# A change to a kernel

A Trainium2 kernel in raw Bass. Each change is traced through the code before it is run; then its result is given, and at the end why.

## The kernel

This version passes the check below. Parts that the changes do not touch are left out, as marked.

~~~python
from contextlib import ExitStack
import numpy as np
import concourse.bass as bass
from concourse import mybir
from concourse.alu_op_type import AluOpType as ALU
BATCHES, TOKENS, D = 16, 512, 512
P = 128
TT = TOKENS // P
FT = D // P
KT = 4 * FT
PAIRS = KT // 2
SLOTS = 4
# ... lines 13 to 19 stand in the diff
ORDER += [("h", f) for f in range(FT)]
# ... lines 21 to 27 stand in the diff
    x_v = x.rearrange("b (p t) d -> b p t d", t=TT)
    out_v = out.rearrange("b (p t) d -> b p t d", t=TT)
    stats_dram = nc.dram_tensor("token_stats", (2, P, 2 * TT), f32, kind="Internal").ap()
    with ExitStack() as ctx:
        def sb(name, shape, dt=f32):
            return ctx.enter_context(nc.sbuf_tensor(name, shape, dt))
        def sem(name):
            return ctx.enter_context(nc.semaphore(name))
# ... lines 36 to 38 left out
        xc = sb("xc", [P, FT, TOKENS])
        stats_bc = sb("stats_bc", [P, P, 2, TT])
        r_sb = sb("r_sb", [P, TT, D])
        cat_hi = sb("cat_hi", [P, SLOTS, 2, TOKENS], f32r)
        with ExitStack() as before:
            v_ring = before.enter_context(nc.sbuf_tensor("v_ring", [P, SLOTS, 2, TOKENS], f32))
        cat_lo = sb("cat_lo", [P, SLOTS, 2, TOKENS], f32r)
        with ExitStack() as prologue:
# ... lines 47 to 72 stand in the diff
        row_ids = sb("row_ids", [P, BATCHES * 2 * TT], i32)
        path_now = sb("path_now", [P, TT], i32)
        class_now = sb("class_now", [P, TT], i32)
        w_tmp = sb("w_tmp", [P, 4])
        minus_half = sb("minus_half", [P, TT])
        eps_col = sb("eps_col", [P, TT])
# ... lines 79 to 88 left out
        yrs = sb("yrs", [P, TT])
        fst = sb("fst", [P, TT, 6])
# ... lines 91 to 96 stand in the diff
        def part(name, *dims):
            at, n = small_at[name]
            v = small_sb[:, at:at + n]
# ... lines 100 to 110 stand in the diff
        last_ps = [made_ps[:, 0, :], made_ps[:, 1, :], o_ps[:, 0, :], o_ps[:, 1, :]]
        small_in = sem("small_in")
        rows_bc_in = sem("rows_bc_in")
# ... lines 114 to 119 stand in the diff
        act_used = sem("act_used")
        half_ready = sem("half_ready")
        cols_cleared = sem("cols_cleared")
        mix_max = sem("mix_max")
# ... lines 124 to 129 stand in the diff
        tables_ready = sem("tables_ready")
        cols_ready = sem("cols_ready")
        class_summed = sem("class_summed")
        class_bias_ready = sem("class_bias_ready")
        net_silu = sem("net_silu")
        net_stats = sem("net_stats")
        net_ve = sem("net_ve")
        net_rs = sem("net_rs")
# ... lines 138 to 143 stand in the diff
        x_in = sem("x_in")
        xT_in = sem("xT_in")
# ... lines 146 to 166 left out
        x_lo_done = sem("x_lo_done")
        centred = sem("centred")
# ... lines 169 to 192 left out
        biased = sem("biased")
        hid_done = sem("hid_done")
# ... lines 195 to 198 left out
        def wait(eng, s, value):
            if not isinstance(value, int) or value > 0:
                eng.wait_ge(s, value)
        tiles = []
        def add(tensor, row, rows=P):
# ... lines 204 to 222 stand in the diff
            eng.wait_ge(stage_in[n % STAGE], 16 * (n // STAGE + 1))
        def released(eng, n):
            if n in PE_TILES:
                eng.wait_ge(pe_used, count(PE_TILES, n))
            if n in ACT_TILES:
                eng.wait_ge(act_used, count(ACT_TILES, n))
# ... lines 229 to 234 left out
        def _(sp):
            def load_x(b):
                wait(sp, ymul, TT * b)
                sp.dma_start(x_sb[:, :, :], x_v[b]).then_inc(x_in, 16)
            def load_ids(b):
                wait(sp, onehot_ready, b)
                wait(sp, scaled_ready, b)
                sp.dma_start(ids_sb[:, :], ids[b]).then_inc(ids_in, 16)
            def load_xT(b):
                wait(sp, v_done, FT * b)
                sp.dma_start(xc[:, :, :].rearrange("q f j -> q (f j)"), xT[b]).then_inc(xT_in, 16)
            def spread_stats(b):
                sp.wait_ge(x_packed, 4 * (b + 1))
# ... lines 248 to 254 stand in the diff
                                 stats_dram[v].rearrange("p m -> (p m)").partition_broadcast(64)
                                 ).then_inc(stats_in[v], 16)
            def store(b, t):
                sp.wait_ge(added[t], 16 * (b + 1))
                sp.dma_start(out_v[b][:, t, :], r_sb[:, t, :]).then_inc(stored[t], 16)
            def stage_load(n):
                src, rows_in_tile = tiles[n]
                if n >= STAGE:
# ... lines 263 to 283 stand in the diff
            def chunk(b, first=False, last=False):
                if not (first or last):
                    load_x(b + 1)
                    load_ids(b + 1)
                    load_xT(b + 1)
                if not first:
# ... lines 290 to 295 stand in the diff
            chunk(0, first=True)
            chunk(1)
            with sp.Fori(0, BATCHES - 3) as i:
# ... lines 299 to 306 left out
        def _(pool):
# ... lines 308 to 358 left out
            def gather_class(b, t):
                pool.wait_ge(ymul, TT * b + t + 1)
                pool.nop(nofuse=True)
                pool.indirect_dma_start(pw_rows[:, t, 0:D], None, cp[:, :],
                                        bass.IndirectOffsetOnAxis(ap=class_now[:, t:t + 1], axis=0)
                                        ).then_inc(class_rows_in[t], 16)
            def y_rstd(b, t):
                rstd(yaggr, TT * b + t + 1, yve, yve_done, yrs, yrs_done, ymv, slice(t, t + 1), TT * b + t + 1)
            def out_rstd(b, t):
                rstd(faggr, TT * b + t + 1, fve, fve_done, frs, frs_done, fmv, slice(t, t + 1), TT * b + t + 1)
            def add_x(b, t):
                pool.wait_ge(out_ready, TT * b + t + 1)
                pool.nop(nofuse=True)
                pool.dma_start(r_sb[:, t, :], x_v[b][:, t, :], accum_op=ALU.add).then_inc(added[t], 16)
            def sum_low(k):
                pool.wait_ge(sum_hi_done, k + 1)
                pool.tensor_tensor(w1_lo[:, k, :], w_sum[k % 2], w1_hi[:, k, :].bitcast(f32),
# ... lines 376 to 410 stand in the diff
                    gather(b + 1, 0)
                    gather(b + 1, 1)
# ... lines 413 to 447 left out
            for t in range(TT):
                out_rstd(BATCHES - 1, t)
# ... lines 450 to 475 stand in the diff
                wait(act, used, 6 * (b - 1) + 5 + i)
                act.activation(cat_hi[:, slot(i), :, :], xc[:, 2 * i:2 * i + 2, :], ACT.Copy).then_inc(x_hi_done, 1)
            def ts_high(b, j):
                act.wait_ge(v_done, FT * b + j + 1)
                act.activation(cat_hi[:, slot(TS0 + j), :, :], v_ring[:, slot(TS0 + j), :, :], ACT.Copy).then_inc(ts_hi_done, 1)
# ... lines 481 to 484 left out
            def y_hat(b, t):
                act.wait_ge(yscaled, TT * b + t + 1)
                act.wait_ge(yrs_done, TT * b + t + 1)
                act.activation(y_sb[:, t, :], y_sb[:, t, :], ACT.Copy, scale=yrs[:, t:t + 1]).then_inc(yhat_done, 1)
            def hidden(b, h):
                act.wait_ge(hid_done, FT * b + h + 1)
                wait(act, second_done, TT * b)
                act.activation(z_sb[:, h, :], hid_ps[:, h, :], ACT.Silu,
                               bias=batch_bias[:, h, bass.ds(b, 1)]).then_inc(z_done, 1)
            def hidden_high(b, i):
                act.wait_ge(z_done, FT * b + 2 * i + 2)
                act.activation(hid_hi[:, 2 * i:2 * i + 2, :], z_sb[:, 2 * i:2 * i + 2, :], ACT.Copy).then_inc(hid_hi_done, 1)
# ... lines 497 to 543 stand in the diff
                hidden_high(b - 1, 1)
                y_hat(b, 0)
# ... lines 546 to 571 left out
        def _(dve):
            def link(ins):
                links[0] += 1
                ins.then_inc(dve_chain, 1)
                dve.wait_ge(dve_chain, links[0])
# ... lines 577 to 583 left out
            def x_low(b, i):
                dve.wait_ge(x_hi_done, 2 * b + i + 1)
                dve.tensor_tensor(cat_lo[:, slot(i), :, :], xc[:, 2 * i:2 * i + 2, :],
                                  cat_hi[:, slot(i), :, :].bitcast(f32), ALU.subtract).then_inc(x_lo_done, 1)
            def stats_here(b):
                if isinstance(b, int) and b == 0:
                    dve.wait_ge(first_stats_in, 32)
                else:
                    for v in range(2):
                        dve.wait_ge(stats_in[v], 16 * b)
            def centre(b):
                dve.wait_ge(x_lo_done, 2 * (b + 1))
# ... lines 596 to 606 stand in the diff
                stats_here(b)
                wait(dve, filled, 6 * (b - 1) + FT)
                dve.scalar_tensor_tensor(scaled[:, :].rearrange("q (t p) -> q t p", t=TT),
                                         ids_sb[:, :].rearrange("q (t p) -> q t p", t=TT), cls_val[:, 0:1],
                                         stats_bc[:, :, 1, :].rearrange("q p t -> q t p"),
# ... lines 612 to 619 stand in the diff
                    dve.wait_ge(used, 6 * b + j - 1)
                dve.tensor_tensor(v_ring[:, slot(TS0 + j), :, :], made_ps[:, :, :],
                                  xc[:, j:j + 1, :].to_broadcast([P, 2, TOKENS]), ALU.mult).then_inc(v_done, 1)
            def ts_low(b, j):
                dve.wait_ge(ts_hi_done, FT * b + j + 1)
                dve.tensor_tensor(cat_lo[:, slot(TS0 + j), :, :], v_ring[:, slot(TS0 + j), :, :],
                                  cat_hi[:, slot(TS0 + j), :, :].bitcast(f32), ALU.subtract).then_inc(ts_lo_done, 1)
            def h_low(b, i):
                dve.wait_ge(h_hi_done, 2 * b + i + 1)
                dve.tensor_tensor(cat_lo[:, slot(H0 + i), :, :], made_ps[:, :, :],
                                  cat_hi[:, slot(H0 + i), :, :].bitcast(f32), ALU.subtract).then_inc(h_lo_done, 1)
            def y_mul(b, t):
                dve.wait_ge(rows_in[t], 16 * (b + 1))
                dve.wait_ge(xrs_done, b + 1)
                wait(dve, filled, 6 * b)
                dve.scalar_tensor_tensor(y_sb[:, t, :], x_sb[:, t, :], xmv[:, t, 0:1], pw_rows[:, t, 0:D],
                                         ALU.subtract, ALU.mult).then_inc(ymul, 1)
# ... lines 637 to 646 left out
            def y_norm(b, t):
                n = TT * b + t + 1
                dve.wait_ge(yaggr, n)
                dve.wait_ge(class_rows_in[t], 16 * (b + 1))
                dve.scalar_tensor_tensor(y_sb[:, t, :], y_sb[:, t, :], ymv[:, t, 0:1], pw_rows[:, t, 0:D],
                                         ALU.subtract, ALU.mult).then_inc(yscaled, 1)
# ... lines 653 to 676 left out
            def last_sum(t):
# ... lines 678 to 682 left out
                dve.scalar_tensor_tensor(r_sb[:, t, :], o_sb[:, t % 2, :], frs[:, t:t + 1], x_sb[:, t, :],
                                         ALU.mult, ALU.add).then_inc(out_ready, 1)
            def out_sum(b, t):
# ... lines 686 to 688 left out
                wait(dve, stored[t], 16 * b)
# ... lines 690 to 702 stand in the diff
                dve.scalar_tensor_tensor(w1_lo[:, i, :], stage[n % STAGE], w_mix[:, j:j + 1],
                                         w1_hi[:, i, :].bitcast(f32), ALU.mult, ALU.subtract).then_inc(dve_used, 1)
            def w2_low(k):
                n = W2[k]
                dve.wait_ge(act_used, count(ACT_TILES, n))
# ... lines 708 to 723 left out
            def class_rows():
                dve.wait_ge(class_summed, 1)
                link(dve.tensor_copy(class_bias[:, :], o_ps[:, 1, :]))
                dve.tensor_tensor(class_bias[AGAIN:AGAIN + 32, :], o_ps[AGAIN:AGAIN + 32, 1, :],
                                  class_bias[AGAIN:AGAIN + 32, :].bitcast(f32),
                                  ALU.subtract).then_inc(class_bias_ready, 1)
# ... lines 730 to 754 stand in the diff
                    dve.tensor_scalar(batch_bias[:, h, :], o_ps[:, 0, h * BATCHES:(h + 1) * BATCHES],
                                      ib1_cols[:, h:h + 1], None, ALU.add).then_inc(batch_bias_ready, 1)
# ... lines 757 to 759 left out
            dve.tensor_scalar(w_tmp[:, 0:1], w_tmp[:, 1:2], -1.0, None, ALU.mult).then_inc(mix_max, 1)
            dve.wait_ge(mix_exp, 1)
            link(dve.reduce_sum(w_tmp[:, 2:3], w_mix, AX.X))
            link(dve.reciprocal(w_tmp[:, 3:4], w_tmp[:, 2:3]))
# ... lines 764 to 837 stand in the diff
                ts_low(b, 0)
# ... lines 839 to 895 left out
        def _(pe):
# ... lines 897 to 908 left out
            def class_sum(i):
                if i == 0:
                    pe.wait_ge(cols_ready, 9)
                pe.wait_ge(dve_used, count(DVE_TILES, MOD[i]))
                pe.matmul(o_ps[:, 1, :], class_cols[:, i, :], w1_hi[:, FT + i, :], start=(i == 0), stop=False)
                ins = pe.matmul(o_ps[:, 1, :], class_cols[:, i, :], w1_lo[:, FT + i, :], start=False, stop=(i == MODS - 1))
                if i == MODS - 1:
# ... lines 916 to 944 stand in the diff
                    wait(pe, h_lo_done, 2 * b)
                    pe.wait_ge(scaled_ready, b + 1)
                    if isinstance(b, int) and b == 0:
                        pe.wait_ge(tables_ready, 1)
# ... lines 949 to 954 left out
            def fill_h(b, i):
# ... lines 956 to 960 left out
                for half in range(2):
                    f = 2 * i + half
# ... lines 963 to 977 stand in the diff
                elif n < H0:
                    pe.wait_ge(ts_lo_done, FT * b + n - TS0 + 1)
            def pair(b, n):
# ... lines 981 to 987 left out
            def first_pair(b):
                pair_ready(b, 0)
                pe.wait_ge(onehot_ready, b + 1)
                for h in range(FT):
# ... lines 992 to 994 left out
                    ins = first_part(1, h)
                ins.then_inc(used, 1)
            def x_pairs():
                for k in range(FT):
                    pe.wait_ge(sum_lo_done, k + 1)
                    pe.wait_ge(x_lo_done, k // 2 + 1)
                    for h in range(FT):
# ... lines 1002 to 1007 stand in the diff
                for h in range(FT):
                    ins = first_part(2 * n + half, h)
                if half:
                    ins.then_inc(used, 1)
            def last_pairs(b, h):
                if h == 0:
                    pe.wait_ge(h_lo_done, 2 * b + 1)
                first_part(KT - 4, h)
                first_part(KT - 3, h)
# ... lines 1017 to 1026 stand in the diff
                for k in range(FT):
                    pe.matmul(acc, hid_hi[:, k, cols], w2_hi[:, k, :], start=(k == 0), stop=False)
                    pe.matmul(acc, hid_lo[:, k, cols], w2_hi[:, k, :], start=False, stop=False)
                    ins = pe.matmul(acc, hid_hi[:, k, cols], w2_lo[:, k, :], start=False, stop=(k == FT - 1))
                ins.then_inc(second_done, 1)
            def last_second(k):
                pe.wait_ge(last_lo_done, k + 1)
                for t in range(TT):
# ... lines 1035 to 1038 left out
                    cols = slice(t * P, (t + 1) * P)
                    pe.matmul(last_ps[t], hid_hi[:, k, cols], w2_hi[:, k, :], start=(k == 0), stop=False)
                    pe.matmul(last_ps[t], hid_lo[:, k, cols], w2_hi[:, k, :], start=False, stop=False)
                    ins = pe.matmul(last_ps[t], hid_hi[:, k, cols], w2_lo[:, k, :], start=False, stop=(k == FT - 1))
                    if k == FT - 1:
# ... lines 1044 to 1083 stand in the diff
                fill(b, 2)
                pair(b, 2)
# ... lines 1086 to 1111 left out
_NETS = ["mem", "noi", "res"]
def kernel(**inputs):
# ... lines 1114 to 1117 left out
    def put(name, a):
        a = np.ascontiguousarray(a)
        arrays[name] = a
        return nc.dram_tensor(name, a.shape, mybir.dt.from_np(a.dtype), kind="ExternalInput").ap()
    def given(name):
        return np.asarray(inputs[name])
    def cond(name):
        return given("L0_cond_" + name)
# ... lines 1126 to 1129 left out
    def turned(tab):
        t = tab.T.reshape(FT, P, -1).transpose(1, 0, 2)
        return np.pad(t, ((0, 0), (0, 0), (0, 5 - t.shape[2]))).reshape(P, -1)
    def features_first(v):
        t = v.T
# ... lines 1135 to 1146 stand in the diff
        class_of=class_of,
        b1T=np.concatenate([cols(cond(n + "_b1")) for n in _NETS], axis=1),
# ... lines 1149 to 1160 stand in the diff
    args = dict(
        x=put("x", xs),
        xT=put("xT", xs.reshape(BATCHES, P, TT, FT, P).transpose(0, 4, 3, 2, 1).reshape(BATCHES, P, FT * TOKENS)),
        ids=put("ids", np.where((np.arange(P) % 32 < SCL)[:, None], by_column(cls), by_column(scl))),
        pid=put("pid", np.stack([pathway.reshape(BATCHES, P, TT), cls.reshape(BATCHES, P, TT)], axis=2)
# ... lines 1166 to 1174 stand in the diff
        int_W1=put("int_W1", cond("int_W1")), int_W2=put("int_W2", cond("int_W2")),
        out=nc.dram_tensor("out", (BATCHES, TOKENS, D), mybir.dt.float32, kind="ExternalOutput").ap(),
# ... lines 1177 to 1180 left out
~~~

## The check

Each version is built for the chip and then run in the instruction-level simulator with its race detector on. The run must end, and the outputs must be finite and agree with the reference within bounds. A version can fail by a data race, a semaphore race, a deadlock, NaN or inf, wrong values, a read of memory that it has not written, or a refusal by the build. The simulator fills memory that was never written with NaN and refuses most reads of bytes that still belong to an earlier tile.

## Change 1, to the kernel above

~~~diff
--- before.py
+++ after.py
@@ -13,7 +13,7 @@
 STAGE = 6
 EPS = 1e-5
 NETS = 3
-NB = NETS * BATCHES
+NR = NETS * 32
 ORDER = [("x", f) for f in range(FT)]
 for _f in range(FT):
     ORDER += [("t", _f), ("s", _f)]
@@ -21,7 +21,7 @@
 MODS = KT - FT
 TS0, H0 = 2, 6
 HI, LO, AGAIN, SCL = 0, 32, 64, 16
-def build(nc, x, xT, ids, pid, small, small_at, scales, rows, net_vecs, pw, cp, W1s, W2s, int_W1, int_W2, out):
+def build(nc, x, xT, ids, pid, small, small_at, tm_g, ms_g, rows, net_vecs, pw, cp, W1s, W2s, int_W1, int_W2, out):
     f32, f32r, i32 = mybir.dt.float32, mybir.dt.float32r, mybir.dt.int32
     ACT = mybir.ActivationFunctionType
     AX = mybir.AxisListType
@@ -47,26 +47,29 @@
             def scratch(name, shape, dt=f32):
                 return prologue.enter_context(nc.sbuf_tensor(name, shape, dt))
             class_cols = scratch("class_cols", [P, MODS, P], f32r)
-            net_h = scratch("net_h", [NB, D])
+            net_h = scratch("net_h", [NR, D])
             stage_more = scratch("stage_more", [P, 2, D])
-            net_hidT = scratch("net_hidT", [P, NETS * FT, NB])
-            mT = scratch("mT", [P, FT, NB])
+            net_hidT = scratch("net_hidT", [P, NETS * FT, 32])
+            mT = scratch("mT", [P, FT, NR])
         hid_hi = sb("hid_hi", [P, FT, TOKENS], f32r)
         with ExitStack() as before:
             z_sb = before.enter_context(nc.sbuf_tensor("z_sb", [P, FT, TOKENS], f32))
         hid_lo = sb("hid_lo", [P, FT, TOKENS], f32r)
         w1_hi = sb("w1_hi", [P, KT, D], f32r)
         w1_lo = sb("w1_lo", [P, KT, D], f32r)
+        with ExitStack() as before:
+            keep = before.enter_context(nc.sbuf_tensor("keep", [P, NETS * FT, D], f32))
         w2_hi = sb("w2_hi", [P, FT, D], f32r)
         w2_lo = sb("w2_lo", [P, FT, D], f32r)
+        o_sb = sb("o_sb", [P, 2, D])
+        rows_bc = sb("rows_bc", [P, 3, D])
         class_tab = sb("class_tab", [P, 2, D], f32r)
+        with ExitStack() as before:
+            net_b2 = before.enter_context(nc.sbuf_tensor("net_b2", [NR, D], f32))
         class_bias = sb("class_bias", [P, D], f32r)
         onehot = sb("onehot", [P, TOKENS], f32r)
         scaled = sb("scaled", [P, TOKENS], f32r)
         ids_sb = sb("ids_sb", [P, TOKENS], i32)
-        o_sb = sb("o_sb", [P, 2, D])
-        net_be = sb("net_be", [NB, D])
-        rows_bc = sb("rows_bc", [P, 3, D])
         b2_bc, g_bc, be_bc = [rows_bc[:, i, :] for i in range(3)]
         small_sb = sb("small_sb", [P, small.shape[1]])
         batch_bias = sb("batch_bias", [P, FT, BATCHES])
@@ -91,6 +94,7 @@
         fmv = sb("fmv", [P, TT, 2])
         fve = sb("fve", [P, TT])
         frs = sb("frs", [P, TT])
+        net_g = sb("net_g", [NR, D])
         nst = sb("nst", [P, 6])
         nmv = sb("nmv", [P, 2])
         nrs = sb("nrs", [P, 2])
@@ -100,11 +104,11 @@
             return v.rearrange("p (a b) -> p a b", b=dims[0]) if dims else v
         w_mix, ident, cls_val = part("aw"), part("identity"), part("class_of")
         b1_cols, ib1_cols = part("b1T"), part("ib1T")
-        sT, shifts = part("sT", BATCHES), part("shifts", 5)
-        stage = [r_sb[:, i, :] for i in range(TT)] + [stage_more[:, 0, :], stage_more[:, 1, :]]
+        sT, shifts, fold = part("sT", BATCHES), part("shifts", 5), part("fold")
+        stage = [r_sb[:, 0, :], r_sb[:, 1, :], stage_more[:, 0, :], stage_more[:, 1, :], r_sb[:, 2, :], r_sb[:, 3, :]]
         w_sum = [y_sb[:, 0, :], y_sb[:, 1, :]]
         tab_raw = y_sb[:, 2:4, :]
-        net_rows = [o_sb[0:NB, 0, :], o_sb[0:NB, 1, :], net_be[:, :]]
+        net_be = rows_bc[0:NR, 2, :]
         hid_ps = ctx.enter_context(nc.psum_tensor("hid_ps", [P, FT, D], f32))
         made_ps = ctx.enter_context(nc.psum_tensor("made_ps", [P, 2, TOKENS], f32))
         o_ps = ctx.enter_context(nc.psum_tensor("o_ps", [P, 2, D], f32))
@@ -114,6 +118,8 @@
         row_ids_in = sem("row_ids_in")
         net_rows_in = sem("net_rows_in")
         table_in = sem("table_in")
+        tab_cleared = sem("tab_cleared")
+        sum_in = [sem(f"sum_in{k}") for k in range(FT)]
         stage_in = [sem(f"stage_in{i}") for i in range(STAGE)]
         pe_used = sem("pe_used")
         dve_used = sem("dve_used")
@@ -124,6 +130,8 @@
         mix_exp = sem("mix_exp")
         mix_ready = sem("mix_ready")
         dve_chain = sem("dve_chain")
+        sum_begun = sem("sum_begun")
+        sum_done = sem("sum_done")
         sum_hi_done = sem("sum_hi_done")
         sum_lo_done = sem("sum_lo_done")
         tab_hi_done = sem("tab_hi_done")
@@ -138,6 +146,7 @@
         m_rows = sem("m_rows")
         net_turned = sem("net_turned")
         mT_ready = sem("mT_ready")
+        batch_summed = sem("batch_summed")
         batch_rows = sem("batch_rows")
         batch_turned = sem("batch_turned")
         batch_bias_ready = sem("batch_bias_ready")
@@ -204,19 +213,13 @@
             tiles.append((tensor[row:row + rows, :], rows))
             return len(tiles) - 1
         SOURCE = {"h": 0, "t": 1, "s": 5}
-        SUM = [[add(int_W1, j * D + k * P) for j in (2, 3, 4)] for k in range(FT)]
-        MOD, NET = [], []
-        for i, (kind, f) in enumerate(ORDER[FT:]):
-            if i == 6:
-                NET += [add(W1s[0], c * P) for c in range(2)]
-                NET += [add(W1s[n], 0, W1s[n].shape[0]) for n in (1, 2)]
-            MOD.append(add(int_W1, SOURCE[kind] * D + f * P))
-        NETW2 = [add(W2s[n], k * P) for n in range(NETS) for k in range(FT)]
+        MOD = [add(int_W1, SOURCE[kind] * D + f * P) for kind, f in ORDER[FT:]]
+        NET = [add(W1s[0], c * P) for c in range(2)] + [add(W1s[n], 0, W1s[n].shape[0]) for n in (1, 2)]
+        NETW2 = [add(W2s[n], k * P) for k in range(FT) for n in range(NETS)]
         W2 = [add(int_W2, k * P) for k in range(FT)]
-        BIAS = [add(int_W1, j * D + k * P) for k in range(FT) for j in (2, 3, 4)]
-        PE_TILES = NET + NETW2 + BIAS
-        ACT_TILES = [s[0] for s in SUM] + MOD + W2
-        DVE_TILES = [n for s in SUM for n in s[1:]] + MOD + W2
+        PE_TILES = NET + NETW2
+        ACT_TILES = MOD + W2
+        DVE_TILES = MOD + W2
         def count(order, n):
             return order.index(n) + 1
         def stage_wait(eng, n):
@@ -248,7 +251,7 @@
                 sp.dma_start(stats_dram.rearrange("v p m -> p v m"),
                              x_pack[:, :, :, :].rearrange("p v s t -> p v (s t)")).then_inc(stats_out, 16)
                 sp.wait_ge(stats_out, 16 * b)
-                wait(sp, centred, b)
+                wait(sp, centred, FT * b)
                 wait(sp, scaled_ready, b)
                 for v in range(2):
                     sp.dma_start(stats_bc[64 * v:64 * v + 64, :, :, :].rearrange("q p s t -> q (p s t)"),
@@ -263,21 +266,26 @@
                     released(sp, n - STAGE)
                 sp.dma_start(stage[n % STAGE][0:rows_in_tile, :], src).then_inc(stage_in[n % STAGE], 16)
             sp.dma_start(small_sb[:, :], small).then_inc(small_in, 16)
+            load_x(0)
+            load_xT(0)
+            sp.wait_ge(tab_cleared, 1)
+            for base in (HI, LO, AGAIN):
+                sp.dma_start(tab_raw[base:base + 5, 0, :], tm_g).then_inc(table_in, 16)
+                sp.dma_start(tab_raw[base + SCL:base + SCL + 3, 1, :], ms_g).then_inc(table_in, 16)
+            for k in range(FT):
+                for j in range(NETS):
+                    row = (2 + j) * D + k * P
+                    sp.dma_start(keep[:, NETS * k + j, :], int_W1[row:row + P, :]).then_inc(sum_in[k], 16)
+                if k == 1:
+                    load_ids(0)
+                    sp.dma_start(row_ids[:, :], pid).then_inc(row_ids_in, 16)
             for n in range(len(tiles)):
-                if n == 3:
-                    load_xT(0)
-                if n == 6:
-                    load_x(0)
-                if n == 9:
-                    load_ids(0)
-                    sp.dma_start(tab_raw, scales).then_inc(table_in, 16)
-                    sp.dma_start(row_ids[:, :], pid).then_inc(row_ids_in, 16)
                 if n == NETW2[0]:
-                    for i in range(3):
-                        sp.dma_start(net_rows[i], net_vecs[:, i, :]).then_inc(net_rows_in, 16)
-                    sp.dma_start(rows_bc[:, :, :], rows.partition_broadcast(P)).then_inc(rows_bc_in, 16)
+                    for i, v in enumerate((net_b2[:, :], net_g[:, :], net_be)):
+                        sp.dma_start(v, net_vecs[:, i, :]).then_inc(net_rows_in, 16)
+                if n == NETW2[6]:
+                    load_x(1)
                 if n == W2[0]:
-                    load_x(1)
                     load_xT(1)
                     load_ids(1)
                 stage_load(n)
@@ -290,6 +298,9 @@
                     store(b - 1, 0)
                 if not last:
                     spread_stats(b + 1)
+                if first:
+                    sp.wait_ge(batch_rows, 1)
+                    sp.dma_start(rows_bc[:, :, :], rows.partition_broadcast(P)).then_inc(rows_bc_in, 16)
                 if not first:
                     for t in range(1, TT):
                         store(b - 1, t)
@@ -376,35 +387,35 @@
                                    ALU.subtract).then_inc(sum_lo_done, 1)
             def net_rstd():
                 pool.wait_ge(net_stats, 1)
-                pool.tensor_tensor(nrs[0:NB, 0:1], nmv[0:NB, 1:2], eps_col[0:NB, 0:1], ALU.add).then_inc(net_ve, 1)
+                pool.tensor_tensor(nrs[0:NR, 0:1], nmv[0:NR, 1:2], eps_col[0:NR, 0:1], ALU.add).then_inc(net_ve, 1)
                 pool.wait_ge(net_ve, 1)
-                pool.tensor_tensor(nrs[0:NB, 1:2], nrs[0:NB, 0:1], minus_half[0:NB, 0:1], ALU.pow).then_inc(net_rs, 1)
+                pool.tensor_tensor(nrs[0:NR, 1:2], nrs[0:NR, 0:1], minus_half[0:NR, 0:1], ALU.pow).then_inc(net_rs, 1)
+            pool.memset(tab_raw, 0.0).then_inc(tab_cleared, 1)
             pool.memset(class_cols[:, :, :].bitcast(f32), 0.0).then_inc(cols_cleared, 1)
-            pool.memset(net_hidT[:, :, :], 0.0).then_inc(cols_cleared, 1)
             pool.memset(minus_half[:, :], -0.5).then_inc(half_ready, 1)
             pool.memset(eps_col[:, :], EPS).then_inc(half_ready, 1)
             pool.memset(split_by[:, :], 4097.0).then_inc(half_ready, 1)
+            pool.memset(net_hidT[:, :, :], 0.0).then_inc(cols_cleared, 1)
+            pool.memset(mT[:, :, :], 0.0).then_inc(cols_cleared, 1)
+            pool.wait_ge(cols_cleared, 3)
             pool.wait_ge(half_ready, 3)
-            sum_low(0)
-            sum_low(1)
+            pool.wait_ge(tab_hi_done, 1)
+            pool.tensor_tensor(class_tab[LO:LO + 32, :, :], tab_raw[LO:LO + 32, :, :],
+                               class_tab[LO:LO + 32, :, :].bitcast(f32), ALU.subtract).then_inc(tables_ready, 1)
+            pool.wait_ge(tables_ready, 1)
+            x_rstd(0)
+            spread_first()
+            for k in range(FT):
+                sum_low(k)
             pool.wait_ge(row_ids_in, 16)
             path_ids(0)
             class_ids(0)
             for t in range(TT):
                 gather(0, t)
-            sum_low(2)
-            x_rstd(0)
-            spread_first()
-            sum_low(3)
-            pool.wait_ge(tab_hi_done, 1)
-            pool.wait_ge(sum_lo_done, FT)
-            pool.tensor_tensor(class_tab[LO:LO + 32, :, :], tab_raw[LO:LO + 32, :, :],
-                               class_tab[LO:LO + 32, :, :].bitcast(f32), ALU.subtract).then_inc(tables_ready, 1)
-            for half in range(2):
-                for t in (2 * half, 2 * half + 1):
-                    gather_class(0, t)
-                for t in (2 * half, 2 * half + 1):
-                    y_rstd(0, t)
+            for t in range(TT):
+                gather_class(0, t)
+            for t in range(TT):
+                y_rstd(0, t)
             def chunk(b, first=False, last=False):
                 if not last:
                     path_ids(b + 1)
@@ -450,26 +461,26 @@
         @block.scalar
         def _(act):
             def sum_first(k):
-                n = SUM[k][0]
-                stage_wait(act, n)
+                act.wait_ge(sum_in[k], 16 * NETS)
                 wait(act, sum_lo_done, k - 1)
-                act.activation(w_sum[k % 2], stage[n % STAGE], ACT.Copy, scale=w_mix[:, 2:3]).then_inc(act_used, 1)
+                act.activation(w_sum[k % 2], keep[:, NETS * k, :], ACT.Copy, scale=w_mix[:, 2:3]).then_inc(sum_begun, 1)
             def sum_high(k):
-                act.wait_ge(dve_used, count(DVE_TILES, SUM[k][2]))
+                act.wait_ge(sum_done, 2 * (k + 1))
                 act.activation(w1_hi[:, k, :], w_sum[k % 2], ACT.Copy).then_inc(sum_hi_done, 1)
             def w_high(i):
                 n, j = MOD[i - FT], SOURCE[ORDER[i][0]]
                 stage_wait(act, n)
                 act.activation(w1_hi[:, i, :], stage[n % STAGE], ACT.Copy, scale=w_mix[:, j:j + 1]).then_inc(act_used, 1)
             def w2_high(k):
+                if k == 0:
+                    act.wait_ge(batch_rows, 1)
                 stage_wait(act, W2[k])
                 act.activation(w2_hi[:, k, :], stage[W2[k] % STAGE], ACT.Copy).then_inc(act_used, 1)
             def nets_silu():
                 act.wait_ge(pe_used, count(PE_TILES, NET[-1]))
                 act.wait_ge(cols_cleared, 2)
                 for i in range(NETS * FT):
-                    n = i // FT
-                    act.activation(net_hidT[:, i, n * BATCHES:(n + 1) * BATCHES], o_ps[:, 0, i * BATCHES:(i + 1) * BATCHES],
+                    act.activation(net_hidT[:, i, 0:BATCHES], o_ps[:, 0, i * BATCHES:(i + 1) * BATCHES],
                                    ACT.Silu, bias=b1_cols[:, i:i + 1]).then_inc(net_silu, 1)
             def x_high(b, i):
                 act.wait_ge(xT_in, 16 * (b + 1))
@@ -497,47 +508,47 @@
             act.wait_ge(mix_max, 1)
             act.activation(w_mix, w_mix, ACT.Exp, bias=w_tmp[:, 0:1]).then_inc(mix_exp, 1)
             act.wait_ge(mix_ready, 1)
+            act.wait_ge(table_in, 16 * 6)
+            act.activation(class_tab[:, :, :], tab_raw, ACT.Copy).then_inc(tab_hi_done, 1)
+            x_high(0, 0)
+            x_high(0, 1)
             sum_first(0)
             sum_first(1)
             sum_high(0)
-            x_high(0, 0)
             sum_first(2)
             sum_high(1)
-            act.wait_ge(table_in, 16)
-            act.activation(class_tab[:, :, :], tab_raw, ACT.Copy).then_inc(tab_hi_done, 1)
             sum_first(3)
             sum_high(2)
-            x_high(0, 1)
             sum_high(3)
-            w_high(4)
-            w_high(5)
             def first_chunk():
+                w_high(4)
+                w_high(5)
+                w_high(6)
                 ts_high(0, 0)
-                w_high(6)
                 w_high(7)
+                w_high(8)
                 ts_high(0, 1)
-                w_high(8)
                 w_high(9)
+                w_high(10)
                 ts_high(0, 2)
-                y_hat(0, 0)
-                y_hat(0, 1)
+                w_high(11)
+                w_high(12)
+                ts_high(0, 3)
+                w_high(13)
+                w_high(14)
+                w_high(15)
+                for t in range(TT):
+                    y_hat(0, t)
                 nets_silu()
-                w_high(10)
-                w_high(11)
-                ts_high(0, 3)
-                for i in range(12, KT):
-                    w_high(i)
-                y_hat(0, 2)
-                y_hat(0, 3)
                 h_high(0, 0)
                 x_high(1, 0)
                 h_high(0, 1)
                 x_high(1, 1)
-                for k in range(FT):
-                    w2_high(k)
                 act.wait_ge(batch_bias_ready, FT)
                 for h in range(FT):
                     hidden(0, h)
+                for k in range(FT):
+                    w2_high(k)
             def chunk(b, last=False):
                 hidden_high(b - 1, 0)
                 ts_high(b, 0)
@@ -596,11 +607,17 @@
                 stats_here(b)
                 mean = stats_bc[:, :, 0, :].rearrange("q p t -> q t p").unsqueeze(1).to_broadcast([P, FT, TT, P])
                 v = xc[:, :, :].rearrange("q f (t p) -> q f t p", t=TT)
-                dve.tensor_tensor(v, v, mean, ALU.subtract).then_inc(centred, 1)
+                dve.tensor_tensor(v, v, mean, ALU.subtract).then_inc(centred, FT)
+            def centre_tile(f):
+                dve.wait_ge(x_lo_done, f // 2 + 1)
+                stats_here(0)
+                v = xc[:, f, :].rearrange("q (t p) -> q t p", t=TT)
+                dve.tensor_tensor(v, v, stats_bc[:, :, 0, :].rearrange("q p t -> q t p"), ALU.subtract).then_inc(centred, 1)
             def onehots(b):
                 dve.wait_ge(ids_in, 16 * (b + 1))
                 if isinstance(b, int) and b == 1:
-                    dve.wait_ge(biased, 1)
+                    dve.wait_ge(biased, FT - 1)
+                    dve.wait_ge(hid_done, 1)
                 else:
                     wait(dve, used, 6 * (b - 1) + 1)
                 dve.tensor_scalar(onehot[:, :], ids_sb[:, :], cls_val[:, 0:1], None, ALU.is_equal).then_inc(onehot_ready, 1)
@@ -612,8 +629,8 @@
                                          ALU.is_equal, ALU.mult).then_inc(scaled_ready, 1)
             def ts_mult(b, j):
                 dve.wait_ge(filled, 6 * b + j + 1)
-                if j == 0:
-                    dve.wait_ge(centred, b + 1)
+                if j == 0 or (isinstance(b, int) and b == 0):
+                    dve.wait_ge(centred, FT * b + (j + 1 if isinstance(b, int) and b == 0 else FT))
                 if j < 2:
                     wait(dve, hid_done, FT * b)
                 else:
@@ -690,13 +707,11 @@
                 dve.scalar_tensor_tensor(r_sb[:, t, :], o_sb[:, t % 2, :], frs[:, t:t + 1], be_bc,
                                          ALU.mult, ALU.add).then_inc(out_ready, 1)
             def sum_blocks(k):
-                dve.wait_ge(act_used, k + 1)
+                dve.wait_ge(sum_begun, k + 1)
                 for j in (1, 2):
-                    n = SUM[k][j]
-                    stage_wait(dve, n)
-                    dve.scalar_tensor_tensor(w_sum[k % 2], stage[n % STAGE], w_mix[:, 2 + j:3 + j], w_sum[k % 2],
-                                             ALU.mult, ALU.add).then_inc(dve_used, 1)
-                    dve.wait_ge(dve_used, 2 * k + j)
+                    dve.scalar_tensor_tensor(w_sum[k % 2], keep[:, NETS * k + j, :], w_mix[:, 2 + j:3 + j], w_sum[k % 2],
+                                             ALU.mult, ALU.add).then_inc(sum_done, 1)
+                    dve.wait_ge(sum_done, 2 * k + j)
             def w_low(i):
                 n, j = MOD[i - FT], SOURCE[ORDER[i][0]]
                 dve.wait_ge(act_used, count(ACT_TILES, n))
@@ -730,25 +745,25 @@
             def nets_stats():
                 dve.wait_ge(pe_used, count(PE_TILES, NETW2[-1]))
                 dve.wait_ge(net_rows_in, 16 * 3)
-                link(dve.tensor_tensor(net_h[:, :], o_ps[0:NB, 0, :], net_rows[0], ALU.add))
-                link(dve.bn_stats(nst[0:NB, :], net_h[:, :]))
-                dve.bn_aggr(nmv[0:NB, :], nst[0:NB, :]).then_inc(net_stats, 1)
+                link(dve.tensor_tensor(net_h[:, :], o_ps[0:NR, 0, :], net_b2[:, :], ALU.add))
+                link(dve.bn_stats(nst[0:NR, :], net_h[:, :]))
+                dve.bn_aggr(nmv[0:NR, :], nst[0:NR, :]).then_inc(net_stats, 1)
             def nets_norm():
                 dve.wait_ge(net_rs, 1)
-                link(dve.tensor_scalar(net_h[:, :], net_h[:, :], nmv[0:NB, 0:1], nrs[0:NB, 1:2],
+                link(dve.tensor_scalar(net_h[:, :], net_h[:, :], nmv[0:NR, 0:1], nrs[0:NR, 1:2],
                                        ALU.subtract, ALU.mult))
-                link(dve.tensor_tensor(net_h[:, :], net_h[:, :], net_rows[1], ALU.mult))
-                dve.tensor_tensor(net_h[:, :], net_h[:, :], net_rows[2], ALU.add).then_inc(m_rows, 1)
+                link(dve.tensor_tensor(net_h[:, :], net_h[:, :], net_g[:, :], ALU.mult))
+                dve.tensor_tensor(net_h[:, :], net_h[:, :], net_be, ALU.add).then_inc(m_rows, 1)
             def nets_weigh():
                 dve.wait_ge(net_turned, 1)
-                turned = o_ps[:, 0, 0:FT * NB].rearrange("p (k q) -> p k q", q=NB)
+                turned = o_ps[:, 0, 0:FT * NR].rearrange("p (k q) -> p k q", q=NR)
                 for n in range(NETS):
-                    cols = slice(BATCHES * n, BATCHES * (n + 1))
+                    cols = slice(32 * n, 32 * n + BATCHES)
                     dve.tensor_scalar(mT[:, :, cols], turned[:, :, cols], w_mix[:, 2 + n:3 + n], None,
                                       ALU.mult).then_inc(mT_ready, 1)
             def batch_copy():
-                dve.wait_ge(pe_used, len(PE_TILES))
-                dve.tensor_copy(net_h[0:BATCHES, :], o_ps[0:BATCHES, 1, :]).then_inc(batch_rows, 1)
+                dve.wait_ge(batch_summed, 1)
+                dve.tensor_copy(net_h[:, :], o_ps[0:NR, 1, :]).then_inc(batch_rows, 1)
             def add_b1():
                 dve.wait_ge(batch_turned, 1)
                 for h in range(FT):
@@ -764,74 +779,73 @@
             dve.tensor_scalar(w_mix, w_mix, w_tmp[:, 3:4], None, ALU.mult).then_inc(mix_ready, 1)
             dve.wait_ge(mix_ready, 1)
             def first_chunk():
+                class_columns()
+                for t in range(TT):
+                    x_stats(0, t)
+                x_low(0, 0)
+                x_low(0, 1)
                 sum_blocks(0)
                 sum_blocks(1)
-                x_low(0, 0)
                 sum_blocks(2)
-                for t in range(TT):
-                    x_stats(0, t)
+                onehots(0)
+                centre_tile(0)
                 sum_blocks(3)
-                x_low(0, 1)
-                class_columns()
-                onehots(0)
-                centre(0)
+                centre_tile(1)
                 ts_mult(0, 0)
                 w_low(4)
                 w_low(5)
                 ts_low(0, 0)
                 w_low(6)
+                w_low(7)
                 ts_mult(0, 1)
-                w_low(7)
+                centre_tile(2)
+                centre_tile(3)
+                ts_low(0, 1)
+                w_low(8)
+                w_low(9)
+                ts_mult(0, 2)
                 dve.wait_ge(sum_lo_done, FT)
                 dve.wait_ge(tables_ready, 1)
                 y_mul(0, 0)
                 y_mul(0, 1)
-                ts_low(0, 1)
-                w_low(8)
-                ts_mult(0, 2)
-                w_low(9)
-                y_add(0, 0)
-                y_add(0, 1)
                 ts_low(0, 2)
-                y_norm(0, 0)
-                y_norm(0, 1)
                 w_low(10)
+                w_low(11)
                 ts_mult(0, 3)
-                w_low(11)
                 y_mul(0, 2)
                 y_mul(0, 3)
                 ts_low(0, 3)
-                w_low(12)
-                y_add(0, 2)
-                w_low(13)
-                y_add(0, 3)
-                w_low(14)
-                y_norm(0, 2)
-                w_low(15)
-                y_norm(0, 3)
+                for t in range(TT):
+                    y_add(0, t)
+                for t in range(TT):
+                    y_norm(0, t)
+                for i in range(12, KT):
+                    w_low(i)
+                h_low(0, 0)
+                nets_stats()
+                x_stats(1, 0)
+                x_stats(1, 1)
                 class_rows()
-                h_low(0, 0)
-                for t in range(TT):
-                    x_stats(1, t)
-                nets_stats()
-                x_low(1, 0)
                 h_low(0, 1)
                 nets_norm()
+                x_stats(1, 2)
+                x_stats(1, 3)
+                nets_weigh()
+                x_low(1, 0)
+                x_low(1, 1)
+                y_mul(1, 0)
+                y_mul(1, 1)
+                batch_copy()
+                add_b1()
+                onehots(1)
+                centre(1)
                 for k in range(FT):
                     w2_low(k)
-                nets_weigh()
-                onehots(1)
-                x_low(1, 1)
-                centre(1)
-                batch_copy()
-                y_mul(1, 0)
-                y_mul(1, 1)
-                add_b1()
-                dve.wait_ge(rows_bc_in, 16)
                 y_add(1, 0)
                 y_add(1, 1)
                 y_norm(1, 0)
                 y_norm(1, 1)
+                dve.wait_ge(rows_bc_in, 16)
             def chunk(b, last=False):
                 ts_mult(b, 0)
                 hidden_low(b - 1, 0)
@@ -916,29 +930,32 @@
                     ins.then_inc(class_summed, 1)
             def nets_output(i):
                 if i == 0:
+                    pe.wait_ge(cols_cleared, 2)
                     pe.wait_ge(net_silu, NETS * FT)
+                k, n = i // NETS, i % NETS
                 stage_wait(pe, NETW2[i])
-                pe.matmul(o_ps[0:NB, 0, :], net_hidT[:, i, :], stage[NETW2[i] % STAGE], start=(i == 0),
-                          stop=(i == NETS * FT - 1)).then_inc(pe_used, 1)
+                pe.matmul(o_ps[32 * n:32 * n + 32, 0, :], net_hidT[:, n * FT + k, :], stage[NETW2[i] % STAGE],
+                          start=(k == 0), stop=(k == FT - 1)).then_inc(pe_used, 1)
             def nets_turn():
                 pe.wait_ge(m_rows, 1)
                 for k in range(FT):
-                    ins = pe.transpose(o_ps[:, 0, k * NB:(k + 1) * NB], net_h[:, k * P:(k + 1) * P], ident[0:NB, 0:NB])
+                    ins = pe.transpose(o_ps[:, 0, k * NR:(k + 1) * NR], net_h[:, k * P:(k + 1) * P], ident[0:NR, 0:NR])
                 ins.then_inc(net_turned, 1)
             def batch_sum(i):
                 if i == 0:
+                    pe.wait_ge(cols_cleared, 3)
                     pe.wait_ge(mT_ready, NETS)
                     pe.wait_ge(class_bias_ready, 1)
                 k, j = i // NETS, i % NETS
-                stage_wait(pe, BIAS[i])
-                pe.matmul(o_ps[0:BATCHES, 1, :], mT[:, k, BATCHES * j:BATCHES * (j + 1)],
-                          stage[BIAS[i] % STAGE], start=(i == 0),
-                          stop=(i == NETS * FT - 1)).then_inc(pe_used, 1)
+                ins = pe.matmul(o_ps[32 * j:32 * j + 32, 1, :], mT[:, k, 32 * j:32 * j + 32], keep[:, i, :],
+                                start=(k == 0), stop=(k == FT - 1))
+                if i == NETS * FT - 1:
+                    ins.then_inc(batch_summed, 1)
             def batch_turn():
                 pe.wait_ge(batch_rows, 1)
                 for k in range(FT):
-                    ins = pe.transpose(o_ps[:, 0, k * BATCHES:(k + 1) * BATCHES],
-                                       net_h[0:BATCHES, k * P:(k + 1) * P], ident[0:BATCHES, 0:BATCHES])
+                    ins = pe.matmul(o_ps[:, 0, k * BATCHES:(k + 1) * BATCHES], net_h[:, k * P:(k + 1) * P], fold[0:NR, :],
+                                    start=True, stop=True)
                 ins.then_inc(batch_turned, 1)
             def fill(b, j):
                 if j == 0:
@@ -963,15 +980,15 @@
                     for t in range(TT):
                         ins = pe.transpose(made_ps[:, half, t * P:(t + 1) * P], y_sb[:, t, f * P:(f + 1) * P], ident)
                 ins.then_inc(filled, 1)
-            def first_part(k, h, start=False):
+            def first_part(k, h, start=False, stop=False):
                 hi, lo = cat_hi[:, slot(k // 2), k % 2, :], cat_lo[:, slot(k // 2), k % 2, :]
                 cols = slice(h * P, (h + 1) * P)
                 acc = hid_ps[:, h, :]
                 pe.matmul(acc, w1_hi[:, k, cols], hi, start=start, stop=False)
                 pe.matmul(acc, w1_hi[:, k, cols], lo, start=False, stop=False)
-                return pe.matmul(acc, w1_lo[:, k, cols], hi, start=False, stop=(k == KT - 1))
-            def bias(h, start):
-                return pe.matmul(hid_ps[:, h, :], class_bias[:, h * P:(h + 1) * P], onehot[:, :], start=start, stop=False)
+                return pe.matmul(acc, w1_lo[:, k, cols], hi, start=False, stop=stop)
+            def bias(h, start=False, stop=False):
+                return pe.matmul(hid_ps[:, h, :], class_bias[:, h * P:(h + 1) * P], onehot[:, :], start=start, stop=stop)
             def pair_ready(b, n):
                 if n < TS0:
                     pe.wait_ge(x_lo_done, 2 * b + n + 1)
@@ -1002,6 +1019,8 @@
                         ins = first_part(k, h, start=(k == 0))
                     if k % 2:
                         ins.then_inc(used, 1)
+                    if k == 2:
+                        fill(0, 0)
             def half_pair(b, n, half):
                 if half == 0:
                     pair_ready(b, n)
@@ -1017,10 +1036,19 @@
                 if h == 0:
                     pe.wait_ge(h_lo_done, 2 * b + 2)
                 first_part(KT - 2, h)
-                first_part(KT - 1, h).then_inc(hid_done, 1)
+                if h == 0 and isinstance(b, int) and b == 0:
+                    first_part(KT - 1, h, stop=False)
+                    pe.wait_ge(class_bias_ready, 1)
+                    for i in range(1, FT):
+                        bias(i).then_inc(biased, 1)
+                    bias(0, stop=True).then_inc(hid_done, 1)
+                else:
+                    first_part(KT - 1, h, stop=True).then_inc(hid_done, 1)
             def second(b, t):
                 if t == 0:
                     pe.wait_ge(hid_lo_done, 2 * (b + 1))
+                    if isinstance(b, int) and b == 0:
+                        pe.wait_ge(dve_used, len(DVE_TILES))
                 wait(pe, o_done, TT * b + t - 1)
                 cols = slice(t * P, (t + 1) * P)
                 acc = o_ps[:, t % 2, :]
@@ -1044,40 +1072,38 @@
                         ins.then_inc(second_done, 1)
             def first_chunk():
                 x_pairs()
-                fill(0, 0)
                 fill(0, 1)
                 pair(0, 2)
                 fill(0, 2)
                 pair(0, 3)
+                fill(0, 3)
+                pair(0, 4)
                 for n in range(NETS):
                     nets_hidden(n)
-                fill(0, 3)
-                pair(0, 4)
+                pair(0, 5)
                 for i in range(8):
                     class_sum(i)
                 fill_h(0, 0)
-                pair(0, 5)
+                for i in range(NETS * FT):
+                    nets_output(i)
                 for i in range(8, MODS):
                     class_sum(i)
                 fill_h(0, 1)
-                for i in range(NETS * FT):
-                    nets_output(i)
-                pe.wait_ge(class_bias_ready, 1)
-                for h in range(FT):
-                    ins = bias(h, start=False)
-                ins.then_inc(biased, 1)
                 last_pairs(0, 0)
+                nets_turn()
                 last_pairs(0, 1)
-                nets_turn()
-                last_pairs(0, 2)
                 for i in range(NETS * FT):
                     batch_sum(i)
+                last_pairs(0, 2)
+                batch_turn()
                 last_pairs(0, 3)
-                batch_turn()
-                pe.wait_ge(dve_used, len(DVE_TILES))
             def chunk(b, last=False):
-                fill(b, 0)
-                first_pair(b)
+                if isinstance(b, int) and b == 1:
+                    first_pair(b)
+                    fill(b, 0)
+                else:
+                    fill(b, 0)
+                    first_pair(b)
                 fill(b, 1)
                 pair(b, 1)
                 second(b - 1, 0)
@@ -1135,12 +1161,15 @@
         t = np.pad(t, ((0, -len(t) % P), (0, 0)))
         return t.reshape(-1, P, BATCHES).transpose(1, 0, 2).reshape(P, -1)
     class_of = np.full((P, 1), -1.0, np.float32)
-    scales = np.zeros((P, 2, D), np.float32)
     for base in (HI, LO, AGAIN):
-        for i, (name, at) in enumerate((("tm_g", base), ("ms_g", base + SCL))):
+        for name, at in (("tm_g", base), ("ms_g", base + SCL)):
             n = len(cond(name))
             class_of[at:at + n, 0] = np.arange(n)
-            scales[at:at + n, i] = cond(name)
+    fold = np.zeros((P, BATCHES), np.float32)
+    net_vecs = np.zeros((NETS, 32, 3, D), np.float32)
+    for n, name in enumerate(_NETS):
+        fold[32 * n:32 * n + BATCHES] = np.eye(BATCHES)
+        net_vecs[n, 0:BATCHES] = np.stack([cond(name + v) for v in ("_b2", "_g", "_be")])
     pieces = dict(
         aw=np.broadcast_to(cond("aw"), (P, 6)),
         identity=np.eye(P, dtype=np.float32),
@@ -1149,12 +1178,12 @@
         ib1T=cols(cond("int_b1")),
         sT=np.concatenate([features_first(given(n)) for n in ("cond_512", "cond_64", "fside_Bx32_0")], axis=1),
         shifts=np.concatenate([turned(cond(n)) for n in ("tm_b", "ms_b", "cp_b")], axis=1),
+        fold=fold,
     )
     small_at, at = {}, 0
     for name, piece in pieces.items():
         small_at[name] = (at, piece.shape[1])
         at += piece.shape[1]
-    net_vecs = np.stack([np.stack([cond(n + v) for v in ("_b2", "_g", "_be")]) for n in _NETS])
     cls, scl = given("itok_BxS_0_4"), given("mask_BxS_ik0")
     pathway = given("itok_BxS_0_999")
     xs = given("x")
@@ -1166,9 +1195,9 @@
                 .transpose(1, 0, 2, 3).reshape(P, BATCHES * 2 * TT)),
         cp=put("cp", cond("cp_g")),
         small=put("small", np.concatenate(list(pieces.values()), axis=1)), small_at=small_at,
-        scales=put("scales", scales),
+        tm_g=put("tm_g", cond("tm_g")), ms_g=put("ms_g", cond("ms_g")),
         rows=put("rows", np.stack([cond("int_b2"), cond("int_g"), cond("int_be")])),
-        net_vecs=put("net_vecs", np.repeat(net_vecs, BATCHES, axis=0)),
+        net_vecs=put("net_vecs", net_vecs.reshape(NR, 3, D)),
         pw=put("pw", np.concatenate([cond("pw_g"), cond("pw_b")], axis=1)),
         W1s=[put(n + "_W1", cond(n + "_W1")) for n in _NETS],
         W2s=[put(n + "_W2", cond(n + "_W2")) for n in _NETS],
~~~

### Trace

1. Hunks in order.
- `NB` becomes `NR`=96; `build` takes `tm_g`, `ms_g`.
- Scratch: `net_h` and `mT` become 96 wide, `net_hidT` 32 wide. `keep` and `net_b2` share addresses with later tensors. `o_sb` and `rows_bc` move, `net_g` is new, and `net_be` is a view of `rows_bc`.
- The order of `stage` changes, and `fold` is a new part.
- Semaphores added: `tab_cleared`, `sum_in`, `sum_begun`, `sum_done`, `batch_summed`.
- Tile lists shrink to MOD, NET, NETW2, W2.
- `centred` now counts tiles.
- SP loads reordered; `rows_bc` is loaded late.
- Pool: more memsets, table and stats work first.
- ACT, DVE and PE first chunks reordered; `centre_tile` added.
- Nets use 32-partition blocks; `batch_turn` becomes a matmul with `fold`.
- `bias` moves into `last_pairs(0,0)`; batch 1 swaps `first_pair` and `fill`.
- Host arrays are reshaped.

2. What does `keep` cover? It is 12*2 KiB = 24 KiB. After it is popped come `w2_hi` 0-8, `w2_lo` 8-16, `o_sb` 16-20 and `rows_bc` 20-26 KiB. So `rows_bc` rows 0 and 1 overlap it, while row 2, holding `net_be`, is at 24-26. The last reader of `keep` is `batch_sum(11)`, then `batch_summed`, then `batch_copy`, then `batch_rows`. `w2_high(0)` waits `batch_rows`, SP waits it before loading `rows_bc`, and `w2_low` follows `batch_copy` on DVE. `net_be` is read in `nets_norm`, before that chain.

3. Are the bytes of `keep` landed before PE reads them? `sum_in[k]` reaches 48 from three DMAs and ACT waits for all 48. Through `sum_hi_done` and `sum_lo_done` this reaches PE's `pe.wait_ge(sum_lo_done, k + 1)` for k=3.

4. `net_b2` has the address of `class_bias`. DVE reads it in the linked add of `nets_stats` and writes `class_bias` later, in `class_rows`. The link and queue order close this.

5. Scratch is class_cols 6, net_h 2, stage_more 4, net_hidT 1.5, mT 1.5 = 15 KiB. The old sum is 6+2+4+2.25+0.75 = 15. `hid_hi` covers 0-8 and `z_sb` 8-16. `hidden(0,0)` writes z after `batch_bias_ready` 4, which follows `batch_turn`, all `batch_sum` and all `nets_output`. W2 tiles are n=28..31, slots 4,5,0,1, all in `r_sb`; the last `stage_more` tiles are 26 and 27, read by PE already. SBUF grows by 64 bytes for `fold`; the total cannot be formed.

6. Small sums: `sum_first(2)` waits `sum_lo_done` 1, `sum_first(3)` waits 2. `sum_blocks(0)` waits `sum_done` 1 then 2; k=3 gives 7 then 8; `sum_high(3)` waits 8. `y_mul(0,0)`, which overwrites `w_sum`, waits `sum_lo_done` 4, and `tab_raw` is protected by `tables_ready`.

7. `tab_raw`: memset, `tab_cleared`, six DMAs, 96, ACT copy. The literal row counts 5 and 3 must match the tables; `shifts` padding to 5 agrees with a maximum of 5, but the table shapes are not printed.

8. Do the memsets of `net_hidT` and `mT` precede their partial writes? ACT waits `cols_cleared` 2. DVE writes `mT` without its own wait, but Pool waits 3 before incrementing `tables_ready`, and DVE waited on that. PE also waits 3.

9. PSUM groups: `nets_output` and `batch_sum` write partitions 32n..32n+31 of one bank, each with start at k=0. The Trainium skill's PSUM page makes the zero region a bank times the quadrants written, so three open groups do not clear each other. `batch_turn` writes four closed groups on disjoint columns, with nothing accumulated afterwards. Padding rows are zero in hidden, b2, g and be; variance 0 plus EPS stays finite. All 96 rows read are written, and `fold` adds rows b, 32+b and 64+b into column b.

10. Bank turnover: bank 0 goes nets_hidden, silu, outputs, stats, turn, weigh, batch_turn, each with a semaphore. Bank 1 goes class_sum, class_rows (`class_bias_ready`), batch_sum, batch_copy. `second(0,t)` comes after `batch_bias_ready` through z and hid_lo.

11. Centring: `centre_tile` adds 1 four times and gives 4; `centre(1)` adds 4, giving 8. `ts_mult(0,j)` waits j+1; `ts_mult(1,0)` waits 8. `spread_stats(1)` waits 4, then 8 for b=2. The Trainium skill says compute semaphores go by 1, and `then_inc(centred, FT)` adds 4; whether the builder objects is not shown, a small risk.

12. `bias` and `onehot`: bias(1..3) bring `biased` to 3, bias(0) gives `hid_done` 1. `onehots(1)` waits both, so all four reads are done. Accumulation stays open for h=1..3, which close in their own `last_pairs`. `class_bias_ready` comes from `class_rows`, before `h_low(0,1)`, so no cycle.

13. Early progress: `fill(0,0)` inside `x_pairs` needs `scaled_ready` 1 and `tables_ready` 1. DVE does `onehots(0)` after `sum_blocks(2)`, and PE at k=2 needs `sum_lo_done` 3, which does not depend on fill. `ts_mult(0,0)` then has `filled` 1, and x_pairs k=3 has `sum_blocks(3)` ahead of that wait. It moves.

14. Nets: NET tiles 14 and 15 need tiles 8 and 9, i.e. w(12) and w(13), which DVE runs after `y_norm`. PE stands in `nets_hidden` with filled=4 already given, so `ts_mult(0,3)`, `ts_high(0,3)` and `ts_low(0,3)` proceed. `nets_silu` runs after `y_hat`, and `fill_h(0,0)` needs `y_hat`, not `nets_silu`. `load_x(1)` at n=22 needs ymul 4, already reached.

15. `x_high(1,0)` needs xT_in 32 and used 5; `load_xT(1)` follows tile 27, which needs `nets_output(5)`. PE runs that before `fill_h(0,1)`, so `h_high(0,1)` arrives.

16. DVE now runs `nets_norm` before `x_stats(1,2)` and `x_stats(1,3)`. If Pool called `x_rstd(1)` before `net_rstd()`, each would wait on the other. Those Pool calls are in lines left out, so this stays an open risk, not a finding.

17. DVE tail: `y_mul(1,0)` before `batch_copy` waits for gathers and `filled` 6, none dependent on the batch sum in printed lines. ACT runs `hidden` then `w2_high`; DVE reaches `w2_low` after `centre(1)`, whose stats come from SP's `spread_stats(1)`, issued before SP waits `batch_rows`. `first_pair(1)` before `fill(1,0)` needs onehot 2 and x_lo 3, both produced.

18. Weighing: no printed line gives a fault. The riskiest new access is `rows_bc` and `w2_hi` over `keep`, closed by the `batch_rows` waits. The remaining doubts are a deadlock from the unseen Pool order, and less the increment by 4 and the table row counts. The forecast is a pass.

Verdict before the run: it passes the check (chance of passing: 77 in 100).

### Result

The version passed the check. It also gave the right result on a Trainium2 chip.

## Why change 1 passed

A near version failed with a data race:

~~~text
RaceCondition: Serialization hazard (Pool instruction with Q7 core 2 writing SBUF partitions 32-47 then Pool instruction with Q7 core 0 writing SBUF partitions 32-47): the earlier instruction is Pool instruction #11 and engine Pool is only synchronized with Pool instructions through #9 when the current instruction issues; two Q7 cores both reading, or both writing, the same 16 SBUF partitions at the same time can corrupt data and hang the Pool engine (seen on trn2 hardware). Make the Pool engine wait for the earlier instruction's completion before it issues the current one.
Earlier instruction:
[cut]
~~~

From that version to this one:

~~~diff
--- before.py
+++ after.py
@@ -398,4 +398,5 @@
             pool.memset(net_hidT[:, :, :], 0.0).then_inc(cols_cleared, 1)
             pool.memset(mT[:, :, :], 0.0).then_inc(cols_cleared, 1)
+            pool.wait_ge(cols_cleared, 3)
             pool.wait_ge(half_ready, 3)
             pool.wait_ge(tab_hi_done, 1)
~~~

The easiest place to break is the Pool prologue. The change moves the memset of `net_hidT` behind the three `half_ready` memsets, adds one of `mT`, and then runs the `tensor_tensor` on `class_tab[LO:LO + 32, :, :]` with no `sum_low` in between.

That instruction starts at partition 32, so its core 0 writes partitions 32-47. A memset over all partitions writes the same ones with core 2. `pool.wait_ge(half_ready, 3)` reaches only the `split_by` memset. `tab_hi_done` follows `tab_cleared`, the first memset. Neither covers the last two.

`pool.wait_ge(cols_cleared, 3)` does: `class_cols`, `net_hidT` and `mT` give one increment each, so 3 needs all of them. The near version lacks only this line, and its message reports Pool synchronized through #9 with #11 outstanding. #11 is likely the `mT` memset and the current instruction the `class_tab` subtraction, since the message as printed names no tensors.

The rule, from the message, is that Pool must wait for the earlier completion when two Q7 cores write the same 16 partitions. The GPSIMD page states the basis: consecutive Pool instructions are no barrier between cores.

In the kernel before the change, both large memsets preceded the `half_ready` ones, and the subtraction also stood behind `pool.wait_ge(sum_lo_done, FT)`.

The trace in hindsight. The forecast was right. The recounts of 15 KiB scratch, tiles 28 to 31 in slots 4, 5, 0, 1, and `centred` at 4 then 8 hold.

Step 8 cited the deciding wait, but only for `net_hidT` and `mT` before their later writers. It never asked which Q7 cores write partitions 32-47, so the most fragile line was credited with less than its job. Step 18 named the `keep` overlap as riskiest instead.

Step 16 rested on left-out Pool lines and step 7 on unprinted table shapes. The run settles both for this program: no deadlock, and the row counts fit. It also settles step 11: the increment by `FT` was accepted, and the chip result was right.

To carry over. When Pool memsets are moved or added ahead of a Pool instruction that starts at another partition, check that a Pool wait covers the completion of the last of them, because the core-to-partition map shifts with the start and Pool order alone is no barrier.
